# A change to a kernel

A Trainium2 kernel in Tile for eight cores. Each change is traced through the code before it is run; then its result is given, and at the end why.

## The inputs

The reference program's inputs, by name, type and shape, before any split over the cores:

~~~text
x: bfloat16 [16, 128, 32, 32]
L0_conv_w_qkv: bfloat16 [1536, 128]
L0_conv_b_qkv: bfloat16 [1536]
L0_conv_w_out: bfloat16 [128, 512]
L0_conv_b_out: bfloat16 [128]
L1_conv_w1: bfloat16 [128, 128, 3, 3]
L1_conv_w2: bfloat16 [128, 128, 3, 3]
L1_conv_gamma1: bfloat16 [128]
L1_conv_beta1: bfloat16 [128]
L1_conv_gamma2: bfloat16 [128]
L1_conv_beta2: bfloat16 [128]
~~~

## The kernel

This version passes the check below.

~~~python
import concourse.bass as bass
import concourse.tile as tile
from concourse import mybir
from concourse.masks import make_identity
F32 = mybir.dt.float32
BF = mybir.dt.bfloat16
ALU = mybir.AluOpType
AF = mybir.ActivationFunctionType
AX = mybir.AxisListType
ET = mybir.EngineType
GROUPS = [list(range(8))]
MAGIC = 12582912.0
NH, C, N, MT = 4, 128, 1024, 8
SC = 128 ** -0.5
NG = [(0, 3), (3, 3), (6, 2)]
DEPTH = 3
def input_shard_spec():
    return {"x": (("core_a", "core_b", "hbm"), None, None, None)}
def kernel(tc, ins, outs):
    nc = tc.nc
    with tc.sbuf_pool(name="const", bufs=1) as cp, tc.sbuf_pool(name="work", bufs=2) as wp, \
         tc.sbuf_pool(name="pp", bufs=6) as ppool, tc.psum_pool(name="ps_s", bufs=4) as pss, \
         tc.psum_pool(name="ps_u", bufs=2) as psu, tc.psum_pool(name="ps_m", bufs=2) as psm:
        every = [cp.tile([128, 8, 2 * N], BF, name=n) for n in ("x1all", "rawall")]
        ags = [cp.tile([128, 8, 3], F32, name=f"ag{i}") for i in range(2)]
        with tc.collective(replica_groups=GROUPS, shared_outs=[t[:] for t in every + ags], sems=8) as cc:
            with tc.manual_schedule(engines={ET.PE, ET.Activation, ET.DVE, ET.SP}):
                _body(tc, nc, ins, outs, cp, wp, ppool, pss, psu, psm, every, ags, cc)
def _body(tc, nc, ins, outs, cp, wp, ppool, pss, psu, psm, every, ags, cc):
    x, out = ins["x"], outs[0]
    x1all, rawall = every
    V, S, P, T = nc.vector, nc.scalar, nc.gpsimd, nc.tensor
    xb = cp.tile([128, 2, N], BF, name="xb")
    wq = cp.tile([128, 12, 128], BF, name="wq")
    wo = cp.tile([128, 512], BF, name="wo")
    bq = cp.tile([12, 128], BF, name="bq")
    wc = [cp.tile([128, 1152], BF, name=f"wc{i}") for i in range(2)]
    ident = cp.tile([128, 128], BF, name="ident")
    vec = cp.tile([128, 5], BF, name="vec")
    make_identity(nc, ident[:])
    w_r = ins["L0_conv_w_qkv"].rearrange("(j p) c -> p j c", p=128)
    xr = x.rearrange("b c h w -> b c (h w)")
    nc.sync.dma_start(out=wq[:, 0:3], in_=w_r[:, 0:3])
    S.dma_start(out=xb[:, 0, 0:512], in_=xr[0][:, 0:512])
    nc.sync.dma_start(out=bq[:], in_=ins["L0_conv_b_qkv"].rearrange("(j p) -> j p", p=128))
    S.dma_start(out=xb[:, 0, 512:1024], in_=xr[0][:, 512:1024])
    nc.sync.dma_start(out=wo[:], in_=ins["L0_conv_w_out"][:, :])
    nc.sync.dma_start(out=wq[:, 3:12], in_=w_r[:, 3:12])
    nc.sync.dma_start(out=xb[:, 1], in_=xr[1])
    for i, k in enumerate(("L1_conv_w1", "L1_conv_w2")):
        nc.sync.dma_start(out=wc[i][:], in_=ins[k].rearrange("o i h w -> o (i h w)"))
    for i, k in enumerate(("L0_conv_b_out", "L1_conv_gamma1", "L1_conv_beta1", "L1_conv_gamma2", "L1_conv_beta2")):
        nc.sync.dma_start(out=vec[:, i:i + 1], in_=ins[k].rearrange("(p o) -> p o", o=1))
    vwa = cp.tile([128, 2, NH, MT, 129], BF, name="vwa")
    P.memset(vwa[:, :, :, :, 128:129], 1.0)
    apad = [cp.tile([128, 34, 34], BF, name=f"apad{i}") for i in range(2)]
    bpad = [cp.tile([128, 34, 34], BF, name=f"bpad{i}") for i in range(2)]
    for t_ in apad + bpad:
        P.memset(t_[:], 128.0)
    ones1 = cp.tile([1, 128], BF, name="ones1")
    P.memset(ones1[:], 1.0)
    st3 = [cp.tile([128, 3], F32, name=f"st3_{i}") for i in range(2)]
    epst = cp.tile([128, 1], F32, name="epst")
    c128 = cp.tile([128, 1], F32, name="c128")
    P.memset(st3[0][:], 1.0)
    P.memset(st3[1][:], 1.0)
    P.memset(epst[:], 1e-5)
    P.memset(c128[:], 128.0)
    x1f = cp.tile([128, 2, N], F32, name="x1f")
    x1b = cp.tile([128, 2, N], BF, name="x1b")
    raw = cp.tile([128, 2, N], BF, name="raw")
    A = cp.tile([128, NH, 128], BF, name="A")
    WV = cp.tile([128, NH, 128], BF, name="WV")
    woT = cp.tile([128, NH, 128], BF, name="woT")
    bT = cp.tile([128, 12], BF, name="bT")
    tb = cp.tile([128, NH], F32, name="tb")
    yc = cp.tile([128, 1], F32, name="yc")
    tall = cp.tile([128, 2, NH, N], BF, name="tall")
    wov = wo[:].rearrange("o (d h) -> o d h", h=NH)
    def pm_tile(dt=F32):
        return psm.tile([128, 512], dt, name="pm", tag="m", padded_shape=None) if False else psm.tile([128, 512], dt, name="pm" + ("b" if dt == BF else "f"), tag="m")
    def w_A(hs):
        pm = pm_tile()
        for i, h in enumerate(hs):
            T.matmul(pm[:, i * 128:(i + 1) * 128], wq[:, 3 * h], wq[:, 3 * h + 1], start=True, stop=True)
        V.tensor_copy(out=A[:, hs[0]:hs[-1] + 1], in_=pm[:, 0:128 * len(hs)].rearrange("p (h c) -> p h c", c=128))
    def w_b():
        pm = pm_tile(BF)
        T.transpose(pm[:, 0:12], bq[:], ident[0:12, 0:12])
        V.tensor_copy(out=bT[:], in_=pm[:, 0:12])
    def w_tb(hs):
        pm = pm_tile()
        for h in hs:
            T.matmul(pm[:, h:h + 1], wq[:, 3 * h + 1], bT[:, 3 * h:3 * h + 1], start=True, stop=True)
        V.tensor_copy(out=tb[:, hs[0]:hs[-1] + 1], in_=pm[:, hs[0]:hs[-1] + 1])
    def w_woT():
        pm = pm_tile(BF)
        for h in range(NH):
            T.transpose(pm[:, h * 128:(h + 1) * 128], wov[:, :, h], ident[:])
        V.tensor_copy(out=woT[:], in_=pm[:].rearrange("p (h c) -> p h c", h=NH))
    def w_WV(hs):
        pm = pm_tile()
        for i, h in enumerate(hs):
            T.matmul(pm[:, i * 128:(i + 1) * 128], wq[:, 3 * h + 2], woT[:, h], start=True, stop=True)
        V.tensor_copy(out=WV[:, hs[0]:hs[-1] + 1], in_=pm[:, 0:128 * len(hs)].rearrange("p (h c) -> p h c", c=128))
    def w_yc():
        pm = pm_tile()
        for h in range(NH):
            T.matmul(pm[:, 0:1], woT[:, h], bT[:, 3 * h + 2:3 * h + 3], start=(h == 0), stop=(h == NH - 1))
        V.tensor_tensor(out=yc[:], in0=pm[:, 0:1], in1=vec[:, 0:1], op=ALU.add)
    def p_t(b, h, j):
        pm = pm_tile()
        sl = slice(j * 512, (j + 1) * 512)
        T.matmul(pm[:], A[:, h], xb[:, b, sl], start=True, stop=True)
        V.tensor_scalar(out=tall[:, b, h, sl], in0=pm[:], scalar1=tb[:, h:h + 1], scalar2=None, op0=ALU.add)
    def p_vw(b, h, q):
        pm = pm_tile()
        for k in range(4):
            mt = q * 4 + k
            T.matmul(pm[:, k * 128:(k + 1) * 128], xb[:, b, mt * 128:(mt + 1) * 128], WV[:, h], start=True, stop=True)
        V.tensor_copy(out=vwa[:, b, h, q * 4:q * 4 + 4, 0:128], in_=pm[:].rearrange("p (m c) -> p m c", c=128))
    wT = [cp.tile([128, 9, 128], BF, name=f"wT{i}") for i in range(2)]
    al = cp.tile([128, 2], F32, name="al")
    offn = cp.tile([128, 1], F32, name="offn")
    wf = [wp.tile([128, 1152], F32, name=f"wf{i}") for i in range(2)]
    wqt = [wp.tile([128, 9, 128], BF, name=f"wqt{i}") for i in range(2)]
    rr = [cp.tile([128, 5], F32, name=f"rr{i}") for i in range(2)]
    def c_max():
        mx = cp.tile([128, 2], BF, name="mx")
        for i in range(2):
            V.tensor_reduce(out=mx[:, i:i + 1], in_=wc[i][:], axis=AX.X, op=ALU.max, apply_absolute_value=True)
        pm = pm_tile(BF)
        for i in range(2):
            T.transpose(pm[0:1, i * 128:(i + 1) * 128], mx[:, i:i + 1], ident[:])
        am = cp.tile([1, 2], BF, name="am")
        V.tensor_reduce(out=am[:], in_=pm[0:1, 0:256].rearrange("p (a b) -> p a b", a=2), axis=AX.X, op=ALU.max)
        pm = pm_tile()
        T.matmul(pm[:, 0:2], ones1[:], am[:], start=True, stop=True)
        V.tensor_scalar(out=al[:], in0=pm[:, 0:2], scalar1=1e-12, scalar2=None, op0=ALU.add)
    def c_q1(i):
        a_ = al[:, i:i + 1]
        rb = cp.tile([128, 1], BF, name=f"rb{i}")
        r, rh, rl, e1, e2 = (rr[i][:, q:q + 1] for q in range(5))
        V.reciprocal(out=r, in_=a_)
        V.tensor_copy(out=rb[:], in_=r)
        V.tensor_copy(out=rh, in_=rb[:])
        V.tensor_tensor(out=rl, in0=r, in1=rh, op=ALU.subtract)
        V.tensor_scalar(out=e1, in0=rh, scalar1=a_, scalar2=1.0, op0=ALU.mult, op1=ALU.subtract)
        V.scalar_tensor_tensor(out=e2, in0=rl, scalar=a_, in1=e1, op0=ALU.mult, op1=ALU.add)
        V.tensor_scalar(out=e2, in0=e2, scalar1=r, scalar2=None, op0=ALU.mult)
        V.tensor_tensor(out=rl, in0=rl, in1=e2, op=ALU.subtract)
    def c_q2(i):
        V.tensor_scalar(out=wf[i][:], in0=wc[i][:], scalar1=rr[i][:, 2:3], scalar2=None, op0=ALU.mult)
    def c_q3(i):
        V.scalar_tensor_tensor(out=wf[i][:], in0=wc[i][:], scalar=rr[i][:, 1:2], in1=wf[i][:], op0=ALU.mult, op1=ALU.add)
    def c_q4(i):
        V.tensor_scalar(out=wf[i][:], in0=wf[i][:], scalar1=1.0, scalar2=-1.0, op0=ALU.min, op1=ALU.max)
        V.tensor_scalar(out=wf[i][:], in0=wf[i][:], scalar1=7.0, scalar2=MAGIC, op0=ALU.mult, op1=ALU.add)
    def c_q5(i):
        V.tensor_scalar(out=wqt[i][:], in0=wf[i][:].rearrange("p (c t) -> p t c", t=9), scalar1=MAGIC, scalar2=None, op0=ALU.subtract)
    def c_tr(i, ks):
        pm = pm_tile(BF)
        for n_, k in enumerate(ks):
            T.transpose(pm[:, n_ * 128:(n_ + 1) * 128], wqt[i][:, k], ident[:])
        V.tensor_copy(out=wT[i][:, ks[0]:ks[-1] + 1], in_=pm[:, 0:128 * len(ks)].rearrange("p (k c) -> p k c", c=128))
    G = [cp.tile([128, 1], F32, name=f"G{i}") for i in range(2)]
    sc2 = [cp.tile([128, 1], F32, name=f"sc2_{i}") for i in range(2)]
    b2 = [cp.tile([128, 1], F32, name=f"b2_{i}") for i in range(2)]
    def c_vec():
        V.tensor_reduce(out=offn[:], in_=wqt[1][:], axis=AX.XY, op=ALU.add)
        V.tensor_scalar(out=offn[:], in0=offn[:], scalar1=-128.0, scalar2=None, op0=ALU.mult)
        for i, (mul, add) in enumerate(((15.0, 128.0), (1.0, 0.0))):
            gm, bt = vec[:, 1 + 2 * i:2 + 2 * i], vec[:, 2 + 2 * i:3 + 2 * i]
            s_ = cp.tile([128, 1], F32, name=f"s_{i}")
            V.tensor_scalar(out=s_[:], in0=al[:, i:i + 1], scalar1=1.0 / 105.0, scalar2=None, op0=ALU.mult)
            V.tensor_tensor(out=sc2[i][:], in0=s_[:], in1=s_[:], op=ALU.mult)
            V.tensor_scalar(out=b2[i][:], in0=bt, scalar1=mul, scalar2=add, op0=ALU.mult, op1=ALU.add)
            V.scalar_tensor_tensor(out=G[i][:], in0=s_[:], scalar=mul, in1=gm, op0=ALU.mult, op1=ALU.mult)
    units = [(b, g, h) for b in range(2) for g in range(3) for h in range(NH)]
    accs, us, ps = {}, {}, {}
    def s_step(i):
        (b, g, h), mt = units[i // MT], i % MT
        n0, gn = NG[g]
        w = gn * 128
        s = pss.tile([128, 512], F32, name="s")
        T.matmul(s[:, 0:w], xb[:, b, mt * 128:(mt + 1) * 128], tall[:, b, h, n0 * 128:n0 * 128 + w], start=True, stop=True)
        p = ppool.tile([128, 384], BF, name="p")
        S.activation(out=p[:, 0:w], in_=s[:, 0:w], func=AF.Exp, scale=SC)
        ps[i] = p
    def u_step(i):
        (b, g, h), mt = units[i // MT], i % MT
        n0, gn = NG[g]
        if mt == 0:
            us[i // MT] = psu.tile([128, 3, 129], F32, name="u")
        u, p = us[i // MT], ps.pop(i)
        for k in range(gn):
            T.matmul(u[:, k], p[:, k * 128:(k + 1) * 128], vwa[:, b, h, mt], start=(mt == 0 and k == 0), stop=(mt == MT - 1), skip_group_check=True)
        if mt == MT - 1:
            drain(i // MT)
    def drain(ui):
        b, g, h = units[ui]
        n0, gn = NG[g]
        u = us.pop(ui)
        if h == 0:
            accs[b, g] = (wp.tile([128, 3, 128], F32, name="acc"), wp.tile([128, 3, 128], BF, name="accb"))
        acc, accb = accs[b, g]
        rc = wp.tile([128, 3], F32, name="rc")
        V.reciprocal(out=rc[:, 0:gn], in_=u[:, 0:gn, 128])
        for k in range(gn):
            if h == 0:
                V.tensor_scalar(out=acc[:, k], in0=u[:, k, 0:128], scalar1=rc[:, k:k + 1], scalar2=None, op0=ALU.mult)
            else:
                dst = accb if h == NH - 1 else acc
                V.scalar_tensor_tensor(out=dst[:, k], in0=u[:, k, 0:128], scalar=rc[:, k:k + 1], in1=acc[:, k], op0=ALU.mult, op1=ALU.add)
    def fin_group(b, g):
        n0, gn = NG[g]
        w = gn * 128
        sl = slice(n0 * 128, n0 * 128 + w)
        r0 = n0 * 4
        accb = accs[b, g][1]
        pm = pm_tile(BF)
        for k in range(gn):
            T.transpose(pm[:, k * 128:(k + 1) * 128], accb[:, k], ident[:])
        V.scalar_tensor_tensor(out=x1f[:, b, sl], in0=pm[:, 0:w], scalar=yc[:], in1=xb[:, b, sl], op0=ALU.add, op1=ALU.add)
        q = wp.tile([128, 384], BF, name="q")
        S.activation(out=q[:, 0:w], in_=x1f[:, b, sl], func=AF.Identity, scale=15.0, bias=c128[:])
        V.tensor_scalar(out=apad[b][:, 1 + r0:1 + r0 + 4 * gn, 1:33], in0=q[:, 0:w].rearrange("p (a c) -> p a c", c=32), scalar1=128.0, scalar2=143.0, op0=ALU.max, op1=ALU.min)
        P.tensor_copy(out=x1b[:, b, sl], in_=x1f[:, b, sl])
    def send(dst, src, i):
        cc.remote_dma_broadcast_einops(dst, src, remote_sem=cc.sems[i], repeat="R p f -> S p R f")
    w_b()
    w_A([0])
    w_tb([0])
    p_t(0, 0, 0)
    w_woT()
    w_WV([0])
    fill = {}
    def at(u, *fs):
        fill.setdefault(u, []).extend(fs)
    at(0, lambda: p_vw(0, 0, 0), lambda: p_vw(0, 0, 1), lambda: p_t(0, 0, 1), lambda: w_A([1, 2, 3]), lambda: w_tb([1, 2, 3]), lambda: p_t(0, 1, 0), lambda: w_WV([1, 2, 3]),
       lambda: p_vw(0, 1, 0))
    at(1, lambda: p_vw(0, 1, 1), lambda: p_t(0, 1, 1), w_yc, lambda: p_t(0, 2, 0), lambda: p_vw(0, 2, 0), lambda: p_vw(0, 2, 1), lambda: p_t(0, 2, 1))
    at(2, lambda: p_t(0, 3, 0), lambda: p_vw(0, 3, 0), lambda: p_vw(0, 3, 1), lambda: p_t(0, 3, 1))
    at(4, c_max)
    at(5, lambda: c_q1(0), lambda: c_q1(1))
    at(6, lambda: c_q2(0), lambda: c_q3(0), lambda: c_q4(0))
    at(7, lambda: c_q5(0), lambda: c_q2(1), lambda: c_q3(1))
    for h in range(NH):
        at(8 + h, *[(lambda h=h, j=j: p_t(1, h, j)) for j in range(2)], *[(lambda h=h, j=j: p_vw(1, h, j)) for j in range(2)])
    at(13, lambda: c_q4(1), lambda: c_q5(1))
    at(14, lambda: c_tr(0, [0, 1, 2, 3]), lambda: c_tr(0, [4, 5, 6, 7]), lambda: c_tr(0, [8]))
    at(15, lambda: c_tr(1, [0, 1, 2, 3]), lambda: c_tr(1, [4, 5, 6, 7]), lambda: c_tr(1, [8]))
    at(17, c_vec)
    late = {}
    for b in range(2):
        for g in range(3):
            if (b, g) != (1, 2):
                late[b * 12 + g * 4 + 4] = (b, g)
    at(13, lambda: send(x1all[:, :, 0:N], x1b[:, 0], 0))
    total = len(units) * MT
    for i in range(total + DEPTH):
        if i < total:
            s_step(i)
        fs = fill.get(i // MT, [])
        if fs and not (i % MT == 0 and i >= MT):
            fs.pop(0)()
        if i >= DEPTH:
            u_step(i - DEPTH)
        if i % MT == 4 and i // MT in late:
            fin_group(*late[i // MT])
    assert not any(fill.values())
    CH = [(0, 0, 16), (0, 16, 16), (1, 0, 16), (1, 16, 8), (1, 24, 8)]
    def conv_chunk(src, w, ps_, b, r0, nr, st):
        o0 = (r0 % 16) * 32
        for k in range(9):
            dy, dx = divmod(k, 3)
            T.matmul(ps_[:, o0:o0 + nr * 32], w[:, k], src[b][:, r0 + dy:r0 + dy + nr, dx:dx + 32], start=(k == 0), stop=(k == 8), skip_group_check=True)
        V.bn_stats(out=st, in_=ps_[:, o0:o0 + nr * 32])
    def stats(st, i, sem):
        V.bn_aggr(out=st3[i][:, 1:3], in_=st[:].rearrange("p a b -> p (a b)"))
        send(ags[i][:], st3[i][:], sem)
        cc.wait_inc(cc.sems[sem], 16, acquire=[ags[i][:]])
        mv = cp.tile([128, 2], F32, name=f"mv{i}")
        sd = cp.tile([128, 3], F32, name=f"sd{i}")
        V.bn_aggr(out=mv[:], in_=ags[i][:].rearrange("p a b -> p (a b)"))
        S.activation(out=sd[:, 0:1], in_=mv[:, 1:2], func=AF.Sqrt, scale=sc2[i][:], bias=epst[:])
        V.reciprocal(out=sd[:, 0:1], in_=sd[:, 0:1])
        r, nk = sd[:, 1:2], sd[:, 2:3]
        V.tensor_scalar(out=r, in0=sd[:, 0:1], scalar1=G[i][:], scalar2=None, op0=ALU.mult)
        return mv, r, nk
    c1 = []
    st = cp.tile([128, 5, 6], F32, name="stc1")
    for n_, (b, r0, nr) in enumerate(CH):
        if r0 % 16 == 0:
            c1.append(pss.tile([128, 512], F32, name="s"))
        conv_chunk(apad, wT[0], c1[-1], b, r0, nr, st[:, n_])
        if n_ == 0:
            fin_group(1, 2)
            warm = cp.tile([128, 1], F32, name="warm")
            S.activation(out=warm[:], in_=epst[:], func=AF.Sqrt)
    mv, r, nk = stats(st, 0, 1)
    kk = cp.tile([128, 1], F32, name="kk")
    V.scalar_tensor_tensor(out=nk, in0=mv[:, 0:1], scalar=r, in1=b2[0][:], op0=ALU.mult, op1=ALU.subtract)
    V.tensor_scalar(out=kk[:], in0=nk, scalar1=-1.0, scalar2=None, op0=ALU.mult)
    for n_ in range(4):
        b, r0 = n_ // 2, (n_ % 2) * 16
        q = wp.tile([128, 512], BF, name="q2")
        if n_ % 2 == 0:
            V.tensor_scalar(out=q[:], in0=c1[n_][:], scalar1=r, scalar2=nk, op0=ALU.mult, op1=ALU.subtract)
        else:
            S.activation(out=q[:], in_=c1[n_][:], func=AF.Identity, scale=r, bias=kk[:])
        V.tensor_scalar(out=bpad[b][:, 1 + r0:17 + r0, 1:33], in0=q[:].rearrange("p (a c) -> p a c", c=32), scalar1=128.0, scalar2=143.0, op0=ALU.max, op1=ALU.min)
    send(x1all[:, :, N:2 * N], x1b[:, 1], 2)
    c2 = []
    st = cp.tile([128, 5, 6], F32, name="stc2")
    for n_, (b, r0, nr) in enumerate(CH):
        if r0 % 16 == 0:
            c2.append(psm.tile([128, 512], F32, name="pmf", tag="m") if b == 0 else psu.tile([128, 512], F32, name="uc", tag="u"))
        conv_chunk(bpad, wT[1], c2[-1], b, r0, nr, st[:, n_])
        o0 = r0 * 32
        S.activation(out=raw[:, b, o0:o0 + nr * 32], in_=c2[-1][:, (r0 % 16) * 32:(r0 % 16 + nr) * 32], func=AF.Identity, bias=offn[:])
        if n_ == 1:
            send(rawall[:, :, 0:N], raw[:, 0], 3)
    mv, r, nk = stats(st, 1, 4)
    send(rawall[:, :, N:2 * N], raw[:, 1], 5)
    k2 = cp.tile([128, 2], F32, name="k2")
    V.tensor_scalar(out=k2[:, 0:1], in0=mv[:, 0:1], scalar1=offn[:], scalar2=r, op0=ALU.add, op1=ALU.mult)
    V.tensor_tensor(out=k2[:, 1:2], in0=b2[1][:], in1=k2[:, 0:1], op=ALU.subtract)
    k = k2[:, 1:2]
    cc.wait_inc(cc.sems[0], 16, acquire=[x1all[:, :, 0:N]])
    cc.wait_inc(cc.sems[2], 16, acquire=[x1all[:, :, N:2 * N]])
    cc.wait_inc(cc.sems[3], 16, acquire=[rawall[:, :, 0:N]])
    cc.wait_inc(cc.sems[5], 16, acquire=[rawall[:, :, N:2 * N]])
    outr = out.rearrange("(r b) c h w -> b r c (h w)", b=2)
    for b in range(2):
        for rk in range(8):
            sl = slice(b * N, (b + 1) * N)
            tmp = wp.tile([128, N], BF, name="tmp")
            fo = ppool.tile([128, N], BF, name="fo")
            if rk % 4 == 0:
                V.tensor_scalar(out=tmp[:], in0=rawall[:, rk, sl], scalar1=r, scalar2=k, op0=ALU.mult, op1=ALU.add)
            else:
                S.activation(out=tmp[:], in_=rawall[:, rk, sl], func=AF.Identity, scale=r, bias=k)
            V.tensor_tensor(out=fo[:], in0=tmp[:], in1=x1all[:, rk, sl], op=ALU.add)
            nc.sync.dma_start(out=outr[b, rk], in_=fo[:])
~~~

## The check

Each version is built for the chip and then run in the instruction-level simulator with its race detector on. The run must end, and the outputs must be finite and agree with the reference within bounds. A version can fail by a data race, a semaphore race, a deadlock, NaN or inf, wrong values, a read of memory that it has not written, or a refusal by the build. The simulator fills memory that was never written with NaN and refuses most reads of bytes that still belong to an earlier tile. Tile gives a tile its slot at its first write; tiles of one tag take their slots in the order in which the code first writes them, while other ready work may be reordered; a deadlock over slots is found when the kernel is built. The race detector takes semaphore waits and drains, with what follows from them, as order. Queue order serves between TensorE's matmuls and transposes, except in the row-tile case below; on another engine it does not order a compute instruction's write after an earlier compute instruction's read, whatever the distance. It also counts as data races, when nothing orders them, two engines on one PSUM bank and 32-partition quadrant, reads included; two matmuls from different row tiles of one tiling mode into one bank and quadrant; and two Pool instructions in which different Q7 cores both read or both write the same 16 partitions, the cores being counted from each operand's start partition. A wait on an engine's compute instruction covers its earlier compute instructions. Most reads of SBUF or PSUM bytes last written under another tensor's name are refused, padding included.

## Change 1, to the kernel above

~~~diff
--- before.py
+++ after.py
@@ -2,6 +2,7 @@
 import concourse.tile as tile
 from concourse import mybir
 from concourse.masks import make_identity
+from concourse.replica_groups import get_cc_xor_peer_info
 F32 = mybir.dt.float32
 BF = mybir.dt.bfloat16
 ALU = mybir.AluOpType
@@ -19,15 +20,16 @@
 def kernel(tc, ins, outs):
     nc = tc.nc
     with tc.sbuf_pool(name="const", bufs=1) as cp, tc.sbuf_pool(name="work", bufs=2) as wp, \
-         tc.sbuf_pool(name="pp", bufs=6) as ppool, tc.psum_pool(name="ps_s", bufs=4) as pss, \
+         tc.sbuf_pool(name="pp", bufs=6) as ppool, tc.sbuf_pool(name="fin", bufs=3) as fpool, tc.psum_pool(name="ps_s", bufs=4) as pss, \
          tc.psum_pool(name="ps_u", bufs=2) as psu, tc.psum_pool(name="ps_m", bufs=2) as psm:
         every = [cp.tile([128, 8, 2 * N], BF, name=n) for n in ("x1all", "rawall")]
         ags = [cp.tile([128, 8, 3], F32, name=f"ag{i}") for i in range(2)]
         with tc.collective(replica_groups=GROUPS, shared_outs=[t[:] for t in every + ags], sems=8) as cc:
             with tc.manual_schedule(engines={ET.PE, ET.Activation, ET.DVE, ET.SP}):
-                _body(tc, nc, ins, outs, cp, wp, ppool, pss, psu, psm, every, ags, cc)
-def _body(tc, nc, ins, outs, cp, wp, ppool, pss, psu, psm, every, ags, cc):
+                _body(tc, nc, ins, outs, cp, wp, ppool, pss, psu, psm, every, ags, cc, fpool)
+def _body(tc, nc, ins, outs, cp, wp, ppool, pss, psu, psm, every, ags, cc, fpool):
     x, out = ins["x"], outs[0]
+    pid = nc.partition_id()
     x1all, rawall = every
     V, S, P, T = nc.vector, nc.scalar, nc.gpsimd, nc.tensor
     xb = cp.tile([128, 2, N], BF, name="xb")
@@ -37,6 +39,8 @@
     wc = [cp.tile([128, 1152], BF, name=f"wc{i}") for i in range(2)]
     ident = cp.tile([128, 128], BF, name="ident")
     vec = cp.tile([128, 5], BF, name="vec")
+    wz = cp.tile([128, 512], BF, name="wz")
+    V.memset(wz[:], 0.0)
     make_identity(nc, ident[:])
     w_r = ins["L0_conv_w_qkv"].rearrange("(j p) c -> p j c", p=128)
     xr = x.rearrange("b c h w -> b c (h w)")
@@ -150,14 +154,14 @@
         V.tensor_scalar(out=e2, in0=e2, scalar1=r, scalar2=None, op0=ALU.mult)
         V.tensor_tensor(out=rl, in0=rl, in1=e2, op=ALU.subtract)
     def c_q2(i):
-        V.tensor_scalar(out=wf[i][:], in0=wc[i][:], scalar1=rr[i][:, 2:3], scalar2=None, op0=ALU.mult)
+        P.tensor_scalar(out=wf[i][:], in0=wc[i][:], scalar1=rr[i][:, 2:3], scalar2=None, op0=ALU.mult)
     def c_q3(i):
-        V.scalar_tensor_tensor(out=wf[i][:], in0=wc[i][:], scalar=rr[i][:, 1:2], in1=wf[i][:], op0=ALU.mult, op1=ALU.add)
+        P.scalar_tensor_tensor(out=wf[i][:], in0=wc[i][:], scalar=rr[i][:, 1:2], in1=wf[i][:], op0=ALU.mult, op1=ALU.add)
     def c_q4(i):
-        V.tensor_scalar(out=wf[i][:], in0=wf[i][:], scalar1=1.0, scalar2=-1.0, op0=ALU.min, op1=ALU.max)
-        V.tensor_scalar(out=wf[i][:], in0=wf[i][:], scalar1=7.0, scalar2=MAGIC, op0=ALU.mult, op1=ALU.add)
+        P.tensor_scalar(out=wf[i][:], in0=wf[i][:], scalar1=1.0, scalar2=-1.0, op0=ALU.min, op1=ALU.max)
+        P.tensor_scalar(out=wf[i][:], in0=wf[i][:], scalar1=7.0, scalar2=MAGIC, op0=ALU.mult, op1=ALU.add)
     def c_q5(i):
-        V.tensor_scalar(out=wqt[i][:], in0=wf[i][:].rearrange("p (c t) -> p t c", t=9), scalar1=MAGIC, scalar2=None, op0=ALU.subtract)
+        P.tensor_scalar(out=wqt[i][:], in0=wf[i][:].rearrange("p (c t) -> p t c", t=9), scalar1=MAGIC, scalar2=None, op0=ALU.subtract)
     def c_tr(i, ks):
         pm = pm_tile(BF)
         for n_, k in enumerate(ks):
@@ -226,8 +230,22 @@
         S.activation(out=q[:, 0:w], in_=x1f[:, b, sl], func=AF.Identity, scale=15.0, bias=c128[:])
         V.tensor_scalar(out=apad[b][:, 1 + r0:1 + r0 + 4 * gn, 1:33], in0=q[:, 0:w].rearrange("p (a c) -> p a c", c=32), scalar1=128.0, scalar2=143.0, op0=ALU.max, op1=ALU.min)
         P.tensor_copy(out=x1b[:, b, sl], in_=x1f[:, b, sl])
+    def gather(dst, src, i):
+        for arm in tc.SwitchCoreId([ET.Pool]):
+            base, r = arm.logical - arm.logical % 8, arm.logical % 8
+            if r:
+                to = get_cc_xor_peer_info(arm.logical, r, node_id_4=arm.node_id_4)
+                cc.remote_dma(dst[:, r], src, remote_sem=cc.sems[i], pid=to.peer_pid, routing_id=to.peer_routing_id, dma_engine_mask=to.peer_dma_mask)
+            else:
+                n_ = sum(get_cc_xor_peer_info(base + q, q, node_id_4=arm.node_id_4).peer_dma_mask.bit_count() for q in range(1, 8))
+                cc.wait_inc(cc.sems[i], n_, acquire=[dst])
     def send(dst, src, i):
         cc.remote_dma_broadcast_einops(dst, src, remote_sem=cc.sems[i], repeat="R p f -> S p R f")
+    def warm_pe(n, w=512):
+        for _ in range(n):
+            pm = pm_tile()
+            T.matmul(pm[:, 0:w], wz[:, 0:128], wz[:, 0:w], start=True, stop=True)
+    warm_pe(6)
     w_b()
     w_A([0])
     w_tb([0])
@@ -241,37 +259,36 @@
        lambda: p_vw(0, 1, 0))
     at(1, lambda: p_vw(0, 1, 1), lambda: p_t(0, 1, 1), w_yc, lambda: p_t(0, 2, 0), lambda: p_vw(0, 2, 0), lambda: p_vw(0, 2, 1), lambda: p_t(0, 2, 1))
     at(2, lambda: p_t(0, 3, 0), lambda: p_vw(0, 3, 0), lambda: p_vw(0, 3, 1), lambda: p_t(0, 3, 1))
-    at(4, c_max)
-    at(5, lambda: c_q1(0), lambda: c_q1(1))
-    at(6, lambda: c_q2(0), lambda: c_q3(0), lambda: c_q4(0))
-    at(7, lambda: c_q5(0), lambda: c_q2(1), lambda: c_q3(1))
+    at(3, c_max)
+    at(4, lambda: c_q1(0))
+    at(5, lambda: c_q1(1), lambda: [f(i) for i in range(2) for f in (c_q2, c_q3, c_q4, c_q5)])
     for h in range(NH):
-        at(8 + h, *[(lambda h=h, j=j: p_t(1, h, j)) for j in range(2)], *[(lambda h=h, j=j: p_vw(1, h, j)) for j in range(2)])
-    at(13, lambda: c_q4(1), lambda: c_q5(1))
-    at(14, lambda: c_tr(0, [0, 1, 2, 3]), lambda: c_tr(0, [4, 5, 6, 7]), lambda: c_tr(0, [8]))
-    at(15, lambda: c_tr(1, [0, 1, 2, 3]), lambda: c_tr(1, [4, 5, 6, 7]), lambda: c_tr(1, [8]))
-    at(17, c_vec)
+        at(4 + 2 * h, *[(lambda h=h, j=j: p_t(1, h, j)) for j in range(2)])
+        at(5 + 2 * h, *[(lambda h=h, j=j: p_vw(1, h, j)) for j in range(2)])
+    for i, u in ((0, 17), (1, 19)):
+        at(u, lambda i=i: c_tr(i, [0, 1, 2, 3]), lambda i=i: c_tr(i, [4, 5, 6, 7]), lambda i=i: c_tr(i, [8]))
+    at(21, c_vec)
     late = {}
     for b in range(2):
         for g in range(3):
             if (b, g) != (1, 2):
                 late[b * 12 + g * 4 + 4] = (b, g)
-    at(13, lambda: send(x1all[:, :, 0:N], x1b[:, 0], 0))
+    at(13, lambda: gather(x1all[:, :, 0:N], x1b[:, 0], 0))
     total = len(units) * MT
     for i in range(total + DEPTH):
         if i < total:
             s_step(i)
         fs = fill.get(i // MT, [])
-        if fs and not (i % MT == 0 and i >= MT):
+        if fs and (i < 3 * MT or i % 2 == 1):
             fs.pop(0)()
         if i >= DEPTH:
             u_step(i - DEPTH)
-        if i % MT == 4 and i // MT in late:
+        if i % MT == 7 and i // MT in late:
             fin_group(*late[i // MT])
     assert not any(fill.values())
     CH = [(0, 0, 16), (0, 16, 16), (1, 0, 16), (1, 16, 8), (1, 24, 8)]
     def conv_chunk(src, w, ps_, b, r0, nr, st):
-        o0 = (r0 % 16) * 32
+        o0 = 0
         for k in range(9):
             dy, dx = divmod(k, 3)
             T.matmul(ps_[:, o0:o0 + nr * 32], w[:, k], src[b][:, r0 + dy:r0 + dy + nr, dx:dx + 32], start=(k == 0), stop=(k == 8), skip_group_check=True)
@@ -291,8 +308,7 @@
     c1 = []
     st = cp.tile([128, 5, 6], F32, name="stc1")
     for n_, (b, r0, nr) in enumerate(CH):
-        if r0 % 16 == 0:
-            c1.append(pss.tile([128, 512], F32, name="s"))
+        c1.append(pss.tile([128, 512], F32, name="s") if n_ < 4 else pm_tile())
         conv_chunk(apad, wT[0], c1[-1], b, r0, nr, st[:, n_])
         if n_ == 0:
             fin_group(1, 2)
@@ -302,44 +318,46 @@
     kk = cp.tile([128, 1], F32, name="kk")
     V.scalar_tensor_tensor(out=nk, in0=mv[:, 0:1], scalar=r, in1=b2[0][:], op0=ALU.mult, op1=ALU.subtract)
     V.tensor_scalar(out=kk[:], in0=nk, scalar1=-1.0, scalar2=None, op0=ALU.mult)
-    for n_ in range(4):
-        b, r0 = n_ // 2, (n_ % 2) * 16
+    for n_, (b, r0, nr) in enumerate(CH):
+        w = nr * 32
         q = wp.tile([128, 512], BF, name="q2")
         if n_ % 2 == 0:
-            V.tensor_scalar(out=q[:], in0=c1[n_][:], scalar1=r, scalar2=nk, op0=ALU.mult, op1=ALU.subtract)
+            V.tensor_scalar(out=q[:, 0:w], in0=c1[n_][:, 0:w], scalar1=r, scalar2=nk, op0=ALU.mult, op1=ALU.subtract)
         else:
-            S.activation(out=q[:], in_=c1[n_][:], func=AF.Identity, scale=r, bias=kk[:])
-        V.tensor_scalar(out=bpad[b][:, 1 + r0:17 + r0, 1:33], in0=q[:].rearrange("p (a c) -> p a c", c=32), scalar1=128.0, scalar2=143.0, op0=ALU.max, op1=ALU.min)
-    send(x1all[:, :, N:2 * N], x1b[:, 1], 2)
+            S.activation(out=q[:, 0:w], in_=c1[n_][:, 0:w], func=AF.Identity, scale=r, bias=kk[:])
+        V.tensor_scalar(out=bpad[b][:, 1 + r0:1 + nr + r0, 1:33], in0=q[:, 0:w].rearrange("p (a c) -> p a c", c=32), scalar1=128.0, scalar2=143.0, op0=ALU.max, op1=ALU.min)
+    gather(x1all[:, :, N:2 * N], x1b[:, 1], 2)
     c2 = []
     st = cp.tile([128, 5, 6], F32, name="stc2")
     for n_, (b, r0, nr) in enumerate(CH):
-        if r0 % 16 == 0:
-            c2.append(psm.tile([128, 512], F32, name="pmf", tag="m") if b == 0 else psu.tile([128, 512], F32, name="uc", tag="u"))
+        c2.append(psu.tile([128, 512], F32, name="uc", tag="u") if n_ < 2 else (pm_tile() if n_ == 2 else pss.tile([128, 512], F32, name="s")))
         conv_chunk(bpad, wT[1], c2[-1], b, r0, nr, st[:, n_])
         o0 = r0 * 32
-        S.activation(out=raw[:, b, o0:o0 + nr * 32], in_=c2[-1][:, (r0 % 16) * 32:(r0 % 16 + nr) * 32], func=AF.Identity, bias=offn[:])
+        S.activation(out=raw[:, b, o0:o0 + nr * 32], in_=c2[-1][:, 0:nr * 32], func=AF.Identity, bias=offn[:])
         if n_ == 1:
-            send(rawall[:, :, 0:N], raw[:, 0], 3)
+            gather(rawall[:, :, 0:N], raw[:, 0], 3)
     mv, r, nk = stats(st, 1, 4)
-    send(rawall[:, :, N:2 * N], raw[:, 1], 5)
+    gather(rawall[:, :, N:2 * N], raw[:, 1], 5)
     k2 = cp.tile([128, 2], F32, name="k2")
     V.tensor_scalar(out=k2[:, 0:1], in0=mv[:, 0:1], scalar1=offn[:], scalar2=r, op0=ALU.add, op1=ALU.mult)
     V.tensor_tensor(out=k2[:, 1:2], in0=b2[1][:], in1=k2[:, 0:1], op=ALU.subtract)
     k = k2[:, 1:2]
-    cc.wait_inc(cc.sems[0], 16, acquire=[x1all[:, :, 0:N]])
-    cc.wait_inc(cc.sems[2], 16, acquire=[x1all[:, :, N:2 * N]])
-    cc.wait_inc(cc.sems[3], 16, acquire=[rawall[:, :, 0:N]])
-    cc.wait_inc(cc.sems[5], 16, acquire=[rawall[:, :, N:2 * N]])
-    outr = out.rearrange("(r b) c h w -> b r c (h w)", b=2)
-    for b in range(2):
-        for rk in range(8):
+    outr = out.rearrange("(r b) c h w -> b c r (h w)", b=2)
+    pieces = [(0, 0, 1, "v"), (0, 1, 1, "v"), (0, 2, 2, "a"), (0, 4, 2, "p"), (0, 6, 2, "v"), (1, 0, 2, "a"), (1, 2, 2, "p"), (1, 4, 2, "v"), (1, 6, 1, "a"), (1, 7, 1, "a")]
+    with tc.If(pid == 0):
+        for b, r0, nr, how in pieces:
             sl = slice(b * N, (b + 1) * N)
-            tmp = wp.tile([128, N], BF, name="tmp")
-            fo = ppool.tile([128, N], BF, name="fo")
-            if rk % 4 == 0:
-                V.tensor_scalar(out=tmp[:], in0=rawall[:, rk, sl], scalar1=r, scalar2=k, op0=ALU.mult, op1=ALU.add)
-            else:
-                S.activation(out=tmp[:], in_=rawall[:, rk, sl], func=AF.Identity, scale=r, bias=k)
-            V.tensor_tensor(out=fo[:], in0=tmp[:], in1=x1all[:, rk, sl], op=ALU.add)
-            nc.sync.dma_start(out=outr[b, rk], in_=fo[:])
+            w = nr * N
+            tmp = fpool.tile([128, 2, N], BF, name="tmp")
+            fo = fpool.tile([128, 2, N], BF, name="fo")
+            segs = [(raw[:, b:b + 1], x1b[:, b:b + 1], 0, 1), (rawall[:, r0 + 1:r0 + nr, sl], x1all[:, r0 + 1:r0 + nr, sl], 1, nr)] if r0 == 0 else [(rawall[:, r0:r0 + nr, sl], x1all[:, r0:r0 + nr, sl], 0, nr)]
+            for src, xs, a0, a1 in segs:
+                if a1 <= a0:
+                    continue
+                if how == "v":
+                    V.tensor_scalar(out=tmp[:, a0:a1], in0=src, scalar1=r, scalar2=k, op0=ALU.mult, op1=ALU.add)
+                else:
+                    S.activation(out=tmp[:, a0:a1], in_=src, func=AF.Identity, scale=r, bias=k)
+                eng = P if how == "p" else V
+                eng.tensor_tensor(out=fo[:, a0:a1], in0=tmp[:, a0:a1], in1=xs, op=ALU.add)
+            nc.sync.dma_start(out=outr[b][:, r0:r0 + nr], in_=fo[:, 0:nr])
~~~

### Trace

1. The hunks in order.
 - Import of `get_cc_xor_peer_info`.
 - New pool `fin`, bufs=3, passed to `_body` as `fpool`. New `pid = nc.partition_id()`.
 - New tile `wz`, zeroed by VectorE.
 - `c_q2` to `c_q5` move from VectorE to Pool (`wf`, `wqt`, `wc`, `rr`).
 - New `gather` (sems 0, 2, 3, 5; `x1all`, `rawall`) and `warm_pe` (tag "m").
 - New fill schedule, pop condition and `fin_group` slot 7.
 - Conv chunks get one PSUM tile each (tags "s", "m", "u"), at offset 0.
 - The bpad loop runs over five chunks.
 - The final waits are removed. The output is written in ten pieces under `tc.If(pid == 0)`.

2. Space: does `fin` still fit? Per partition, each tile rounded to 32 bytes.
 - Const pool: `x1all`+`rawall` 65536, `ag` 192, `xb` 4096, `wq` 3072, `wo` 1024, `bq` 256, `wc` 4608, `ident` 256, `vec` 32, `wz` 1024, `vwa` 16512, four pads 9344, `ones1` 256, `st3`/`epst`/`c128` 128. Running total 106336.
 - `x1f` 8192, `x1b` 4096, `raw` 4096, `A`/`WV`/`woT` 3072, `bT`/`tb`/`yc` 96, `tall` 16384, `wT` 4608: 146880. The remaining small tiles come to 992: 147872.
 - Work pool, two buffers a tag: `wf` 18432, `wqt` 9216, `acc` 3072, `accb` 1536, `rc` 64, `q` 1536, `q2` 2048: 35904. Total 183776.
 - `p` 768·6 = 4608: 188384. `fin`: 2 tags · 3 · 4096 = 24576: 212960.
 The Trainium skill's SBUF page gives about 208 KiB usable, which is 212992. The sum fits by 32 bytes. Hidden allocations of the builder (inside `make_identity` or the collective) are not printed, and whether `wf` really takes two slots per tag, with one tile each, is not printed either. On the printed lines it fits, but this stays a real risk.

3. Pool quantization. `P.tensor_scalar(out=wf[i][:], in0=wc[i][:], scalar1=rr[i][:, 2:3], ...)`: all operands are in SBUF, so the rule that Pool cannot reach PSUM is kept. `rr` is written by VectorE in `c_q1`, at units 4 and 5. The quantizing lambda is second in unit 5, after `c_q1(1)`. Pool read-after-write on `wf` gets Tile's semaphores, and every operand starts at partition 0, so each Q7 core keeps its own 16 partitions. In-place `in1=wf` is elementwise. The Trainium skill does not say whether Pool takes a scalar_tensor_tensor; nothing printed forbids it. The arithmetic is the same fp32 sequence. `wqt` is read first at unit 17, and tracked. No fault shown.

4. Fill schedule by hand. Unit 0 has 8 items at i=0..7. Unit 1 has 7 at i=8..14, and unit 2 has 4 at 16..19.
 - Unit 1 scores at i=8 need `tall[0,1,0:384]`: `p_t(0,1,0)` pops at i=5. `u_step` of unit 1 begins at i=11 and reads mt=4 at i=15; `p_vw(0,1,1)` pops at 8.
 - Unit 2 scores at i=16: `p_t(0,2,0)` pops at 11. Unit 3 scores at 24: `p_t(0,3,0)` pops at 16.
 - From i=24 only odd i pop, four per unit. Unit 4 holds 3, unit 5 holds 4, units 6 to 11 hold 2, units 17 and 19 hold 3. The assert holds.
 - Batch 1 starts at unit 12; its last `p_vw` is in unit 11. Closed.

5. `fin_group` at slot 7. Group (0,0) drains unit 3 at i=31+3=34; the group runs at i=39; the next group's first drain is at 42. Group (0,2) runs at i=12·8+7=103; `gather(x1all..., 0)` pops at i=105, so `x1b[:, 0]` has all three pieces. Two `acc`/`accb` buffers suffice. Closed.

6. `warm_pe(6)`: six tiles of tag "m" over two slots, written by TensorE only. `wz` is fully written by `V.memset(wz[:], 0.0)` first. TensorE queue order serves between the writes, which all use the full array. Closed.

7. Conv PSUM. c1: four "s" tiles fill bufs=4, the fifth is tag "m". `fin_group(1, 2)` takes its "m" tile after chunk 0 and releases it before the fifth matters. c2: two "u", one "m" beside c1[4] (two slots), then two "s" that take slots of c1[0] and c1[1], whose readers are in the bpad loop earlier. No slot cycle.
 Does a read pass a chunk's written columns? `c1[n_][:, 0:w]` with w=512 or 256 equals what `conv_chunk` writes at `o0 = 0`; the `raw` read is `0:nr * 32`. `q[:, 0:w]` matches too. bpad rows: (1,24,8) gives 25..32, joined to 17..24. Each chunk's `start` now clears only its own bank. Closed.

8. `gather`: who sends where? For r=3, xor with 3 gives the base core, slot `dst[:, 3]`. Cores 1 to 7 fill slots 1 to 7 on core 0. Core 0 waits for the sum of the seven senders' mask bit counts, the same masks the senders pass. Waiting for the total means no subset can satisfy it. This rests on one increment per masked engine, which agrees with the Trainium skill's DMA account of one increment per participating engine; the remote form is not printed. Each semaphore has one use. The stats use sems 1 and 4 with 16, unchanged.

9. Can core 0's Pool wait close a cycle? At sem 0 the others send after only local work. At sem 2 they send `x1b[:, 1]`, local as well. At sem 3 they need stats 0, whose `send` from core 0 precedes conv 2 by data. For sem 5 the others send `raw[:, 1]`, which also needs only stats 0. If Tile moves a block on Pool, the same program moves it on all cores, and the switch is one block depending on its source. No cycle found.

10. Removed end waits: who now orders the reads of `x1all` and `rawall`? `cc.wait_inc(cc.sems[i], n_, acquire=[dst])` in core 0's arm covers the slice, and the readers sit under `pid == 0`, so only core 0 reads. Slot 0 is never sent; is it read? For `r0 == 0` the segment is `raw[:, b:b + 1]`, `x1b[:, b:b + 1]`, and the gathered part begins at slot 1. Closed.

11. Pieces. (0,0,1): the second segment has a0=a1=1 and is skipped, though the empty slice `rawall[:, 1:1, sl]` is formed; whether slicing accepts it is not printed. (0,2,2): slots 2,3 into `tmp[:, 0:2]`. (1,0,2): own slot into column 0, slot 1 into column 1. (1,7,1): slot 7. Ranks 0..7 are covered for both b, and `fo[:, 0:nr]` is fully written before the DMA. `P.tensor_tensor` takes SBUF only. Three slots rotate with tracked releases.

12. Only core 0 now writes `out`, where every core did before. If the check read each core's copy, unwritten NaN would show. How outputs are collected is not printed; the deliberate gather to core 0 works only where core 0's copy counts, and no printed line contradicts that.

13. Weighing. No race, cycle, stale read or wrong index follows from the printed lines. The riskiest new access is the read of `rawall`/`x1all` on core 0 without the old waits, closed by the `acquire=[dst]` wait in `gather`. Remaining risks, in order: a build refusal from the 32-byte margin, then outputs of the other cores. The forecast is a pass with moderate confidence.

Verdict before the run: it passes the check (chance of passing: 64 in 100).

### Result

The version was refused by the build.

~~~text
ValueError: I-703: Engine Pool is invalid for TensorScalarPtr instruction. Must be DVE. A scalar_tensor_tensor runs only on the Vector engine (DVE), and the compiler refuses the program. Use nc.vector.scalar_tensor_tensor
~~~

## Trying a fix

The build refuses with I-703: Pool is invalid for a TensorScalarPtr instruction, and the text names `scalar_tensor_tensor`, which runs only on VectorE. The only such call on Pool is `P.scalar_tensor_tensor` in `c_q3`; the change turned its `V` into `P`. The lambda in unit 5 emits it for both weights. A repair has to form `wc * rr[1:2] + wf` from instructions Pool takes: one `tensor_scalar` product and one `tensor_tensor` sum. The product needs 4608 bytes per partition. Step 2 leaves only 32, but its 18432 for `wf` already counts two buffers for each of the names `wf0` and `wf1`, and one of each is never written. A second tile of the same name takes that slot. Moving the line back to VectorE would also build, but would put part of the quantization there again.

~~~diff
--- before.py
+++ after.py
@@ -157,5 +157,7 @@
         P.tensor_scalar(out=wf[i][:], in0=wc[i][:], scalar1=rr[i][:, 2:3], scalar2=None, op0=ALU.mult)
     def c_q3(i):
-        P.scalar_tensor_tensor(out=wf[i][:], in0=wc[i][:], scalar=rr[i][:, 1:2], in1=wf[i][:], op0=ALU.mult, op1=ALU.add)
+        wh = wp.tile([128, 1152], F32, name=f"wf{i}")
+        P.tensor_scalar(out=wh[:], in0=wc[i][:], scalar1=rr[i][:, 1:2], scalar2=None, op0=ALU.mult)
+        P.tensor_tensor(out=wf[i][:], in0=wh[:], in1=wf[i][:], op=ALU.add)
     def c_q4(i):
         P.tensor_scalar(out=wf[i][:], in0=wf[i][:], scalar1=1.0, scalar2=-1.0, op0=ALU.min, op1=ALU.max)
~~~

No `scalar_tensor_tensor` stays on Pool. The product of two bf16 values is exact in fp32, so the sum keeps its bits, and the second buffer of each `wf` name adds no space. The message's word TensorScalarPtr leaves a risk that the per-partition scalar of `c_q2` is refused too. The empty slice `rawall[:, 1:1, sl]`, the 32-byte margin and the `tc.If` block may hide a second fault. A pass is somewhat likelier than not. Chance of passing: 60 in 100.

The patched version was refused by the build.

~~~text
ValueError: Not enough space for pool "fin" with 24 kb per partition, max_allocated=0 in MemoryType.SB. There was 23.875 kb per partition left
Pool allocated at kernel.py:23
~~~

### A second try, on top of the first

The first fault is gone: the message no longer names I-703, and a space fault shows instead. The second `wf` tile shares its name's two counted buffers, so it adds nothing. `fin`, which the change added, needs two names times three buffers of 4096 bytes: 24576, the message's 24 kb. Left are 23.875 kb, or 24448, so 128 bytes are missing. Step 2 had a margin of 32 for the printed tiles; likely the builder's own allocations take another 160. A repair has to free 128 bytes. The `work` pool gives `wqt0` and `wqt1` two buffers of 2304 each, but each name has one tile. Placed in `const`, with one buffer, they free 4608 bytes, whereas fewer buffers in `fin` would take back part of the change's rotation.

~~~diff
--- before.py
+++ after.py
@@ -128,5 +128,5 @@
     offn = cp.tile([128, 1], F32, name="offn")
     wf = [wp.tile([128, 1152], F32, name=f"wf{i}") for i in range(2)]
-    wqt = [wp.tile([128, 9, 128], BF, name=f"wqt{i}") for i in range(2)]
+    wqt = [cp.tile([128, 9, 128], BF, name=f"wqt{i}") for i in range(2)]
     rr = [cp.tile([128, 5], F32, name=f"rr{i}") for i in range(2)]
     def c_max():
~~~

`const` grows by 4608 bytes and `work` shrinks by 9216, so the space left becomes 29056 against the 24576 that `fin` needs. Each `wqt` is written once and keeps its slot, so no order changes. What remains untried is the run itself: the counts that `gather` announces per arm, the reads inside `tc.If`, and whether only the first core's `out` is compared. These weigh more than the space now. Chance of passing: 66 in 100.

The patched version passed the check.

The pass confirms that Pool takes the split product and sum, `c_q2` included, and that the space suffices; the patched version was not run on a chip. It cures both faults and keeps the quantization on Pool. It gives up only the unused second buffers of `wqt`; two buffers in `fin` would also fit. The first try's "would also build" is false: the space fault remained. The 160 bytes are a guess at left-out allocations.

## Why change 1 failed

The build ties an instruction kind to an engine: a scalar_tensor_tensor belongs to VectorE, and that rule comes from the message. Before the change the call stood on `V`, and no pool `fin` existed.

The second rule is that each pool here reserves its number of buffers times the size of the largest tile of every tag (for the SBUF tiles here, the tile's name), whether or not all the buffers are used. The reservations of all SBUF pools that are open together, with what the builder itself takes, have to fit one partition.

On a chip. The build refuses this version, so no program exists and nothing reaches a chip.

The trace in hindsight. Step 3 went wrong. It wrote "nothing printed forbids it" and closed with "No fault shown", so the absence of a rule served as proof of legality. The printed code gave a warning: every `scalar_tensor_tensor` before the change is on `V`, and the only calls printed on `P` there are `memset` and `tensor_copy`. Certainty needed the builder's engine rule.

Steps 2 and 13 named the second fault as a risk, a refusal from the 32-byte margin over left-out allocations. The total of 212960 holds for the printed tiles, but such a margin is too thin to forecast a fit.

Step 8 says core 0 "waits" and step 9 asks about "core 0's Pool wait". By default `cc.wait_inc` executes nothing and holds no engine; core 0's later accesses of `acquire=[dst]` wait. Step 10's conclusion survives on that basis.

To carry over. When a change moves vector instructions to Pool, check each instruction kind separately: a scalar_tensor_tensor must stay on VectorE or be split into tensor_scalar and tensor_tensor. An unstated rule is not evidence that the engine accepts it. A space total that fits by a few bytes on the printed tiles is not evidence of a fit either; look for reserved buffers that no tile uses.
